# Splitting the diagonal score blocks of the self-attention pair loop into two ordered row-half steps

A Trainium2 kernel in raw Bass, reviewed for correctness before it was run.

## The reference

~~~python
import numpy as np
import jax
import jax.numpy as jnp
def _softmax(x, axis=-1):
    return jax.nn.softmax(x, axis=axis)
def _gelu(x):
    return jax.nn.gelu(x, approximate=True)
def _silu(x):
    return jax.nn.silu(x)
def _sigmoid(x):
    return jax.nn.sigmoid(x)
def _layernorm(x, axis=-1, eps=1e-05):
    m = jnp.mean(x, axis=axis, keepdims=True)
    v = jnp.var(x, axis=axis, keepdims=True)
    return (x - m) / jnp.sqrt(v + eps)
def _scatter_add(tgt, idx, src, axis=0):
    return tgt.at[idx].add(src)
def _segment_sum(src, seg, n):
    return jax.ops.segment_sum(src, seg, n)
kernel_name = 'mk_decoder_preln_d1_seqx_r8_2435d9'
def setup_inputs(seed: int=0):
    np.random.seed(seed)
    _w = jnp.asarray
    def _rec_inputs():
        import jax
        import jax.numpy as jnp
        _rk = jax.random.key(seed)
        x = -0.0003929 + 0.9999 * jax.random.normal(jax.random.fold_in(_rk, 1), (1, 1024, 128), jnp.float32)
        _lenS = 1024 - jax.random.randint(jax.random.fold_in(_rk, 7), (1,), 0, max(1, 1024 // 4) + 1, jnp.int32)
        _lenS2 = 6404 - jax.random.randint(jax.random.fold_in(_rk, 8), (1,), 0, max(1, 6404 // 4) + 1, jnp.int32)
        _ctx_1024P = jax.random.normal(jax.random.fold_in(_rk, 11), (1, 16, 128), jnp.float32)
        _ctx_1024c = jax.random.dirichlet(jax.random.fold_in(_rk, 511), 0.3 * jnp.ones((16,), jnp.float32), (1, 6404))
        _ctx_1024t = jnp.einsum('bsk,bkd->bsd', _ctx_1024c, _ctx_1024P)
        _ctx_1024t = _ctx_1024t * jax.lax.rsqrt(jnp.mean(jnp.square(_ctx_1024t)) + 1e-12) * 0.953939
        ctx_1024 = 2.81802e-05 + 1.00001 * (_ctx_1024t + 0.3 * jax.random.normal(jax.random.fold_in(_rk, 611), (1, 6404, 128), jnp.float32))
        _validS = jnp.arange(1024)[None, :] < _lenS[:, None]
        _validS2 = jnp.arange(6404)[None, :] < _lenS2[:, None]
        _causal = jnp.tril(jnp.ones((1024, 1024), dtype=bool))
        mask_BxSxS2_ik0 = jnp.where(jnp.broadcast_to(_validS2[:, None, :], (1, 1024, 6404)), 0, 1).astype(jnp.int32)
        return (x, ctx_1024, mask_BxSxS2_ik0)
    x, ctx_1024, mask_BxSxS2_ik0 = _rec_inputs()
    def _L0_attn_setup():
        import jax, jax.numpy as jnp
        import numpy as np
        import math
        B, S, D = (4, 256, 128)
        H = 16
        HD = D // H
        DL = 32
        LAMBDA_DECAY = 0.01
        key = jax.random.key(seed)
        ks = jax.random.split(key, 8)
        sc = lambda fan_in: 1.0 / math.sqrt(fan_in)
        return {'x': jax.random.normal(ks[0], (B, S, D), dtype=jnp.float32), 'W_q': jax.random.normal(ks[1], (D, D), dtype=jnp.float32) * sc(D), 'W_k': jax.random.normal(ks[2], (D, D), dtype=jnp.float32) * sc(D), 'W_v': jax.random.normal(ks[3], (D, D), dtype=jnp.float32) * sc(D), 'W_o': jax.random.normal(ks[4], (D, D), dtype=jnp.float32) * sc(D), 'W_down_kv': jax.random.normal(ks[5], (D, DL), dtype=jnp.float32) * sc(D), 'W_up_k': jax.random.normal(ks[6], (DL, D), dtype=jnp.float32) * sc(DL), 'W_up_v': jax.random.normal(ks[7], (DL, D), dtype=jnp.float32) * sc(DL)}
    _L0_attn_all = _L0_attn_setup()
    _L0_attn_in = {k: v for k, v in _L0_attn_all.items() if k in ('W_q', 'W_k', 'W_v', 'W_o', 'W_down_kv', 'W_up_k', 'W_up_v')}
    del _L0_attn_all
    def _L0_xattn_setup():
        import jax, jax.numpy as jnp
        import numpy as np
        NEG = -1000000.0
        key = jax.random.key(seed)
        k1, k2, k3, k4, k5 = jax.random.split(key, 5)
        B, Lq, Lm, Din, Dout = (8, 256, 256, 128, 128)
        query = jax.random.normal(k1, (B, Lq, Din), dtype=jnp.float32)
        memories = jax.random.normal(k2, (B, Lm, Dout), dtype=jnp.float32)
        mask = jax.random.randint(k3, (B, Lq, Lm), 0, 2, dtype=jnp.int32)
        bound = 1.0 / np.sqrt(Din)
        W = jax.random.uniform(k4, (Dout, Din), minval=-bound, maxval=bound, dtype=jnp.float32)
        b = jax.random.uniform(k5, (Dout,), minval=-bound, maxval=bound, dtype=jnp.float32)
        return {'query': query, 'memories': memories, 'mask': mask, 'W': W, 'b': b}
    _L0_xattn_all = _L0_xattn_setup()
    _L0_xattn_in = {k: v for k, v in _L0_xattn_all.items() if k in ('W', 'b')}
    del _L0_xattn_all
    def _L0_ffn_setup():
        import jax, jax.numpy as jnp
        import numpy as np
        BLOCK = 16
        _GRID = jnp.array([0.0, 0.5, 1.0, 1.5, 2.0, 3.0, 4.0, 6.0], dtype=jnp.float32)
        _MID = jnp.array([0.25, 0.75, 1.25, 1.75, 2.5, 3.5, 5.0], dtype=jnp.float32)
        def fp4_quant_dequant(x):
            shape = x.shape
            xb = x.reshape(shape[:-1] + (shape[-1] // BLOCK, BLOCK))
            scale = jnp.max(jnp.abs(xb), axis=-1, keepdims=True) / 6.0
            scale = jnp.maximum(scale, jnp.float32(1e-12))
            xn = xb / scale
            idx = jnp.searchsorted(_MID, jnp.abs(xn))
            q = _GRID[idx] * jnp.sign(xn) * scale
            return q.reshape(shape)
        def fp4_linear(x, w):
            xq = fp4_quant_dequant(x)
            wq = fp4_quant_dequant(w)
            return jnp.einsum('bsk,nk->bsn', xq, wq)
        key = jax.random.key(seed)
        k1, k2, k3, k4 = jax.random.split(key, 4)
        H, I = (128, 352)
        x = jax.random.normal(k1, (4, 512, H), dtype=jnp.float32)
        w_gate = jax.random.normal(k2, (I, H), dtype=jnp.float32) * 0.02
        w_up = jax.random.normal(k3, (I, H), dtype=jnp.float32) * 0.02
        w_down = jax.random.normal(k4, (H, I), dtype=jnp.float32) * 0.02
        return {'x': x, 'w_gate': w_gate, 'w_up': w_up, 'w_down': w_down}
    _L0_ffn_all = _L0_ffn_setup()
    _L0_ffn_in = {k: v for k, v in _L0_ffn_all.items() if k in ('w_gate', 'w_up', 'w_down')}
    del _L0_ffn_all
    return {'x': x, 'ctx_1024': ctx_1024, 'mask_BxSxS2_ik0': mask_BxSxS2_ik0, 'L0_attn_W_q': _L0_attn_in['W_q'], 'L0_attn_W_k': _L0_attn_in['W_k'], 'L0_attn_W_v': _L0_attn_in['W_v'], 'L0_attn_W_o': _L0_attn_in['W_o'], 'L0_attn_W_down_kv': _L0_attn_in['W_down_kv'], 'L0_attn_W_up_k': _L0_attn_in['W_up_k'], 'L0_attn_W_up_v': _L0_attn_in['W_up_v'], 'L0_xattn_W': _L0_xattn_in['W'], 'L0_xattn_b': _L0_xattn_in['b'], 'L0_ffn_w_gate': _L0_ffn_in['w_gate'], 'L0_ffn_w_up': _L0_ffn_in['w_up'], 'L0_ffn_w_down': _L0_ffn_in['w_down']}
def reference(x, ctx_1024, mask_BxSxS2_ik0, L0_attn_W_q, L0_attn_W_k, L0_attn_W_v, L0_attn_W_o, L0_attn_W_down_kv, L0_attn_W_up_k, L0_attn_W_up_v, L0_xattn_W, L0_xattn_b, L0_ffn_w_gate, L0_ffn_w_up, L0_ffn_w_down):
    import jax
    import jax.numpy as jnp
    def _L0_attn_ref(x, W_q, W_k, W_v, W_o, W_down_kv, W_up_k, W_up_v):
        import jax, jax.numpy as jnp
        import numpy as np
        import math
        B, S, D = (4, 256, 128)
        H = 16
        HD = D // H
        DL = 32
        LAMBDA_DECAY = 0.01
        b, s, d = x.shape
        q = x @ W_q
        k = x @ W_k
        v = x @ W_v
        latent_kv = (k + v) @ W_down_kv
        k_rec = (latent_kv @ W_up_k).reshape(b, s, H, HD).transpose(0, 2, 1, 3)
        v_rec = (latent_kv @ W_up_v).reshape(b, s, H, HD).transpose(0, 2, 1, 3)
        qh = q.reshape(b, s, H, HD).transpose(0, 2, 1, 3)
        scores = jnp.einsum('bhqd,bhkd->bhqk', qh, k_rec) / math.sqrt(d)
        t = jnp.arange(s, dtype=jnp.float32)
        decay = jnp.exp(-LAMBDA_DECAY * jnp.abs(t[:, None] - t[None, :]))
        scores = scores * decay[None, None, :, :]
        attn = jax.nn.softmax(scores, axis=-1)
        out = jnp.einsum('bhqk,bhkd->bhqd', attn, v_rec)
        out = out.transpose(0, 2, 1, 3).reshape(b, s, d)
        return out @ W_o
    def _L0_xattn_ref(query, memories, mask, W, b):
        import jax, jax.numpy as jnp
        import numpy as np
        NEG = -1000000.0
        q = jnp.einsum('bqi,oi->bqo', query, W) + b
        add_mask = (1.0 - mask.astype(q.dtype)) * NEG
        logits = jnp.einsum('bqd,bmd->bqm', q, memories) + add_mask
        weights = jax.nn.softmax(logits, axis=-1)
        out = jnp.einsum('bqm,bmd->bqd', weights, memories)
        return out
    def _L0_ffn_ref(x, w_gate, w_up, w_down):
        import jax, jax.numpy as jnp
        import numpy as np
        BLOCK = 16
        _GRID = jnp.array([0.0, 0.5, 1.0, 1.5, 2.0, 3.0, 4.0, 6.0], dtype=jnp.float32)
        _MID = jnp.array([0.25, 0.75, 1.25, 1.75, 2.5, 3.5, 5.0], dtype=jnp.float32)
        def fp4_quant_dequant(x):
            shape = x.shape
            xb = x.reshape(shape[:-1] + (shape[-1] // BLOCK, BLOCK))
            scale = jnp.max(jnp.abs(xb), axis=-1, keepdims=True) / 6.0
            scale = jnp.maximum(scale, jnp.float32(1e-12))
            xn = xb / scale
            idx = jnp.searchsorted(_MID, jnp.abs(xn))
            q = _GRID[idx] * jnp.sign(xn) * scale
            return q.reshape(shape)
        def fp4_linear(x, w):
            xq = fp4_quant_dequant(x)
            wq = fp4_quant_dequant(w)
            return jnp.einsum('bsk,nk->bsn', xq, wq)
        gate = fp4_linear(x, w_gate)
        y = fp4_linear(x, w_up)
        h = jax.nn.silu(gate) * y
        return fp4_linear(h, w_down)
    x = x + _L0_attn_ref(_layernorm(x, axis=-1), L0_attn_W_q, L0_attn_W_k, L0_attn_W_v, L0_attn_W_o, L0_attn_W_down_kv, L0_attn_W_up_k, L0_attn_W_up_v)
    x = x + _L0_xattn_ref(_layernorm(x, axis=-1), ctx_1024, mask_BxSxS2_ik0, L0_xattn_W, L0_xattn_b)
    x = x + _L0_ffn_ref(_layernorm(x, axis=-1), L0_ffn_w_gate, L0_ffn_w_up, L0_ffn_w_down)
    return x
_drawn_inputs = setup_inputs
def setup_inputs(seed=0):
    import zlib
    import numpy as np
    out = dict(_drawn_inputs(seed))
    spreads = {}
    factors = {'L0_ffn_w_gate': 8.0, 'L0_ffn_w_up': 8.0, 'L0_ffn_w_down': 8.0}
    for name, (base, spread) in spreads.items():
        noise = np.random.default_rng([zlib.crc32(name.encode()), seed]).standard_normal(out[name].shape)
        drawn = base * np.exp(spread * noise) if base else spread * noise
        out[name] = jnp.asarray(drawn.astype(out[name].dtype))
    for name, factor in factors.items():
        out[name] = (out[name] * factor).astype(out[name].dtype)
    return out
~~~

## The kernel before

This version failed with a data race:

~~~text
PsumBankConflict: PSUM bank conflict (core 0): PE WRITE(banks) and the earlier PE WRITE(banks) both use PSUM bank 2, partitions 0-31, and nothing orders them: the earlier instruction is PE instruction #199 and engine PE is only synchronized with PE instructions through #188. PSUM collision: two Tensor Engine matmuls from different row tiles (stationary operands at SBUF partitions 0 and 64, tiling mode 64x128) write the same PSUM bank quadrant (partitions 0-127 and 0-127) without ordering. The PE array runs different row tiles of one tiling mode concurrently; on trn2 this is NRT error 1004 (PSUM_COLLISION) at 4 or more fp32 columns per matmul and silently wrong sums at 1-2 columns. Order the two with a semaphore wait, or put them on different banks. (neuron-cc's scheduler fences such pairs, in a pass concourse does not run; Tile serializes the accesses to each PSUM bank.)
Prior Instruction I-4249 :  PE Matmult out=[dt.float32@banks_set+1152:[[4096, 128], [1, 128]]] in=[dt.bfloat16@operands_0_set+8704:[[16384, 63], [1, 128]], dt.bfloat16@operands_0_set+13312:[[16384, 63], [1, 128]]] start_tensor_calc=False stop_tensor_calc=True tile_size=(64, 128) tile_position=(0, 0) 
Current Instruction I-4250 :  PE Matmult out=[dt.float32@banks_set+1280:[[4096, 128], [1, 128]]] in=[dt.bfloat16@operands_0_set+1056768:[[16384, 63], [1, 128]], dt.bfloat16@operands_0_set+1060864:[[16384, 63], [1, 128]]] start_tensor_calc=False stop_tensor_calc=True tile_size=(64, 128) tile_position=(64, 0) 
~~~

Parts that the change does not touch are left out, as marked.

~~~python
from contextlib import ExitStack
import numpy as np
import concourse.bass as bass
from concourse import mybir
ALU = mybir.AluOpType
ACT = mybir.ActivationFunctionType
AX = mybir.AxisListType
F32 = mybir.dt.float32
BF16 = mybir.dt.bfloat16
I32 = mybir.dt.int32
F32R = mybir.dt.float32r
P = 128
BANK = 512
HEADS = 16
LAMBDA_DECAY = 0.01
NEG = -1000000.0
LN_EPS = 1e-5
BLOCK = 16
PARTS = 3
SLOTS = PARTS * (PARTS + 1) // 2
ONES_PAIR = 1.0 + 127.0 * 2.0 ** -16
ROW_HALF = 64
MATH_ROWS = 60
SHIFT_ROW = 60
FULL_ROWS = SHIFT_ROW + PARTS
HG = 4
HH = HG // 2
VW = 32
def decoder_layer(nc, x, ctx, mask, w_q, w_k, w_v, w_o, w_down_kv, w_up_k, w_up_v,
                  xw, xb, w_gate, w_up, w_down, out):
    S, D = x.shape[1], x.shape[2]
    S2 = ctx.shape[1]
    DL = w_down_kv.shape[1]
    FF = w_gate.shape[0]
    HD = D // HEADS
    NT = S // P
    NG = HEADS // HG
    NH = S // BANK
    TPB = BANK // P
    NK = -(-S2 // P)
    NKF = S2 // P
    KREM = S2 - NKF * P
    NC = -(-S2 // BANK)
    MP = 2 * BANK
    NMP = -(-S2 // MP)
    NF = -(-FF // P)
    SCALE = float(D) ** -0.5
    MID_TOKEN = S // 2
    ROUNDER = 1.5 * 2.0 ** 22
    TIE_DOWN = 1.0 - 2.0 ** -22
    NKW = FF // P
    assert FF > NKW * P
    assert D == P and HD == 8 and KREM > 0
    UNITS = HG * TPB
    BLKS = NH * NT
    PAIRS = NG * BLKS // 2
    PU = 2 * HG + 1
    MAX_LEAD = 7
    MEM_FRONT = 19
    SCALE_UNITS = (28, 36, 44)
    QUANT_PAIR = 3
    MEM_UNIT = 8
    MEM_LAG = 2
    EARLY_PAIR = PAIRS - 4
    EARLY_J = 4
    EARLY_MASKS = 6
    WARM_UP = 28
    KEEP_WARM = 4
    TAIL_NORM = 40
    TAIL_HIDDEN = 46
    LEAD = 7
    with ExitStack() as stack:
        def sb(name, shape, dt=F32):
            return stack.enter_context(nc.sbuf_tensor(name, shape, dt))
        def sem(name):
            return stack.enter_context(nc.semaphore(name))
        PS = stack.enter_context(nc.psum_tensor("banks", [P, 8, BANK], F32))
        k_scratch = nc.dram_tensor("key_parts", [2, SLOTS, HD, HEADS, S], BF16, kind="Internal").ap()
        q_scratch = nc.dram_tensor("query_parts", [2, NH, SLOTS, HD, HEADS, BANK], BF16, kind="Internal").ap()
# ... lines 80 to 96 left out
        EXP_W = 2 * BANK
        NE = -(-S2 // EXP_W)
        esum = sb("esum", [P, NT, NE]); rden = sb("rden", [P, NT])
        with ExitStack() as first_stack:
            def sb0(name, shape, dt=F32):
                return first_stack.enter_context(nc.sbuf_tensor(name, shape, dt))
# ... lines 103 to 113 left out
        NB = 2
        with ExitStack() as self_stack:
            def sb1(name, shape, dt=F32):
                return self_stack.enter_context(nc.sbuf_tensor(name, shape, dt))
# ... lines 118 to 122 left out
        OPB = 4 * HG * S // 2
# ... lines 124 to 129 left out
        NRING = 4
        mring = sb("mring", [P, NRING, MP], I32)
        mask_0 = sb("mask_0", [P, 3, BANK], I32)
        MEM_CUTS = (0, 13, 26, 39, NK)
        EM = NC + EARLY_MASKS
        assert NRING * MP == NT * HEADS * VW
        def operand(buf, which):
            return ops[buf][:, which, 0:HH, :]
        QL, KL, QU, KU = range(4)
        SPLIT_ORDER = (KL, QL, QU, KU)
        turn_of = SPLIT_ORDER.index
        def queries(buf, which, half):
            return ops[buf][:, which, 0:HH, :].rearrange("p h n -> p (h n)").rearrange(
                "p (a h n) -> p a h n", a=NH, h=HH)[:, half, :, :]
        KEY_SLOTS = (slice(1, 6, 2), slice(0, 5, 4), slice(2, 3))
        QUERY_SLOTS = (slice(0, 3), slice(3, 5), slice(5, 6))
        assert SLOTS == 6
        def row_half(r, rows):
            return slice(ROW_HALF * r, ROW_HALF * r + rows)
        def max_place(mu):
            r, m = mu % 2, mu % UNITS // 2
            return 2 * r + m // TPB, m % TPB
        def stores_of(w):
            return PARTS * (NH if w == QU else 1)
        def early_mask_room(n):
            i, w = n % EARLY_MASKS, chunk(n % NC)[1]
# ... lines 156 to 158 left out
        def early_slot(n, j):
            return (n - EARLY_PAIR) * PU + j - EARLY_J
        EARLY_SLOTS = (PAIRS - EARLY_PAIR) * PU - EARLY_J
        def early_rows(s):
# ... lines 163 to 166 left out
        def early_logits(s):
            c = -(-12 * (s - 12) // 19)
            return c if s >= 12 and c < NC and 12 + 19 * c // 12 == s else None
        def early_mask(n, j):
            return {(28, 4): 0, (28, 6): 1, (28, 8): 2, (29, 0): 3, (29, 2): 4, (29, 4): 5,
# ... lines 172 to 181 left out
            small = turnT[:, :, :].rearrange("p a n -> p (a n)").rearrange("p (w a n) -> p w a n", w=4, a=2)
            return [small[:, i, 0, 0:nb], small[:, i, 1, 0:nb]] + [
                a[:, 0:nb * BLOCK] for a in (wguT[:, :, :].rearrange("p a n -> p (a n)"),
                                             wdT[:, :, :].rearrange("p j n -> p (j n)"),
                                             hT[:, :, :].rearrange("p j n -> p (j n)"))]
        wk_sb, wv_sb, wdn_sb = decay[:, 0:D], decay[:, D:2 * D], decay[:, 2 * D:2 * D + DL]
        wuk_sb, wuv_sb = decay[0:DL, 3 * D:4 * D], decay[0:DL, 4 * D:5 * D]
        ident_n = qc_hi[:, 1, :]
        mem_back = oT[:, :, :].rearrange("p a (t d) -> p (a t) d", d=D)
        assert MEM_FRONT + NG * NH * BANK // D == NK
        def first_mem(k, rows):
            return mem_front[0:rows, k, :] if k < MEM_FRONT else mem_back[0:rows, k - MEM_FRONT, :]
        def spare_rows(b, w):
            return ops[b][:, w, 0:HH, :].rearrange("p h n -> p (h n)").bitcast(F32)
        flat = lambda a: a.rearrange("p a b -> p (a b)")
        e_minus, e_plus = flat(probs[:, 0:2, :]), flat(probs[:, 2:4, :])
        scaled = [probs[:, 4, :], probs[:, 5, :]]
        wq_dh, wuk_dh = probs[:, 6, 0:D], probs[0:DL, 6, D:2 * D]
        wkvT, wdnT = probs[:, 6, 2 * D:3 * D], probs[0:DL, 6, 3 * D:4 * D]
        w_lift, w_rec = probs[:, 7, 0:2 * D], probs[:, 7, 2 * D:4 * D]
        s_x = sem("x_loaded"); s_w = sem("weights_loaded"); s_wk = sem("kv_weights_loaded"); s_mem = [sem(f"mem_loaded_{i}") for i in range(4)]; s_mf = sem("first_mem_front_loaded"); s_mb = sem("first_mem_back_loaded"); s_fw = sem("ffn_loaded")
        s_ident = sem("ident_ready"); s_iota = sem("iota_ready"); s_iota2 = sem("iota_clamped")
        s_tab = sem("tables_ready"); s_spare = [sem(f"spare_rows_set_{b}") for b in range(NB)]; s_qz = sem("query_rows_cleared"); s_pool = sem("pool_chain"); s_idc = sem("identity_copy_ready")
        s_var = sem("variance_ready"); s_rstd = sem("rstd_ready"); s_xn = sem("xn_ready")
        s_wsum = sem("kv_weights_summed"); s_wl = sem("weights_laid_out")
        s_wp = sem("weight_product_psum"); s_wc = sem("weight_product_taken")
        s_xTp = sem("xT_psum"); s_xTc = sem("xT_taken"); s_kq = sem("kq_psum"); s_v = sem("v_psum"); s_vt = sem("v_taken")
        s_xwp = sem("xwT_psum"); s_xwc = sem("xwT_taken")
        s_scaled = sem("scaled_ready"); s_hi = sem("hi_ready"); s_rem = sem("remainder_ready")
        s_mid = sem("mid_ready"); s_lo = sem("lo_ready"); s_scr = [sem(f"scratch_written_{w}") for w in range(4)]
        s_op = [[sem(f"lower_operands_loaded_{b}") for b in range(NB)], [sem(f"upper_operands_loaded_{b}") for b in range(NB)]]
        s_scr0 = sem("first_half_written"); s_op0 = sem("first_half_operands_loaded"); s_mt = sem("memT_psum_ready"); s_mtc = sem("memT_psum_taken")
        s_vclear = sem("v_ext_cleared")
        dch = sem("vector_chain")
        s_mx = sem("max_scores_ready"); s_mxd = sem("max_scores_taken")
        s_mT = sem("maxT_ready"); s_sp = sem("shift_split"); s_sh = [sem("shift_loaded_0"), sem("shift_loaded_1")]
        s_st = sem("scoresT_ready"); s_p = sem("probs_ready"); s_sel = sem("diag_selected")
        s_pv = sem("pv_block_done"); s_pu = sem("pv_diag_done"); s_ot = sem("oT_taken")
        s_o1 = sem("o_rows_ready"); s_o2 = sem("attn_rows_ready"); s_o3 = sem("attnT_psum"); s_o4 = sem("attnT_ready")
        s_o5 = sem("wo_ready"); s_o6 = sem("x2_var_ready"); s_o7 = sem("x2_rstd_ready"); s_o8 = sem("x2n_ready")
        s_o9 = sem("x2nT_psum"); s_o10 = sem("x2nT_ready"); s_qb = sem("qc_biased"); s_q1 = sem("qc_psum"); s_q2 = sem("qc_ready")
        s_ql = sem("qc_low_ready"); s_mlo = sem("memT_low_ready"); s_mhi = sem("memT_high_ready"); s_mls = sem("memT_low_psum")
        s_mk = [sem(f"mask_loaded_{i}") for i in range(NRING)]
        s_me = [sem(f"early_mask_loaded_{i}") for i in range(EARLY_MASKS)]
        s_ma = sem("mask_added_ready"); s_mu = sem("mask_used")
        s_lg = sem("logits_ready"); s_lt = sem("logits_taken"); s_nm = sem("neg_max_ready")
        s_e = sem("exp_done"); s_pt = sem("pT_psum"); s_pc = sem("pT_ready"); s_ov = sem("pv_chunk_done")
        s_x3 = sem("x3_ready")
        s_fwq = sem("ffn_weight_quantized"); s_fsc = sem("ffn_weight_scales_ready"); s_fwt = sem("ffn_weightT_psum"); s_fwc = sem("ffn_weightT_taken")
        s_f1 = sem("x3_var_ready"); s_f2 = sem("x3_rstd_ready"); s_f3 = sem("xq_ready"); s_f4 = sem("xqT_psum")
        s_f5 = sem("xqT_ready"); s_f6 = sem("gate_up_ready"); s_f7 = sem("tanh_ready"); s_f8 = sem("hq_ready")
        s_f9 = sem("hqT_psum"); s_f10 = sem("hqT_ready"); s_f11 = sem("y_psum"); s_f12 = sem("y_ready"); s_fg = sem("gated_ready"); s_fh = sem("hidden_ready")
        s_out = sem("out_written")
        block = stack.enter_context(nc.Block())
        def unit(b, i):
            half, pair, odd = b // NT, b % NT // 2, b % 2
            head = 2 * (i // 2) + (i + odd) % 2
            on = i % 2 == 0
            return head, (half if on else 1 - half) * TPB + pair, half
        def max_slot(mu):
            return (mu + max(mu - 1, 0) // UNITS) % 2
        def rows_slot(hg):
            return (hg + 1) % 2
        NMASK = (NT - 1) * NMP - EARLY_MASKS // 2
        def mask_tile(n):
            return (n + EARLY_MASKS // 2) // NMP + 1
        def attn_turn(t, c):
            first = NC - LEAD + 1
            return (t + 3, c - first) if c >= first else (t + 2, c + NC - first)
        def chunk(c):
            return c * BANK, min(BANK, S2 - c * BANK)
        def tiles_of(c):
            return [(k, min(P, S2 - k * P)) for k in range(c * TPB, min((c + 1) * TPB, NK))]
        def logits_bank(n):
            return 4 + n % 2 if n < NC else n % 2
# ... lines 257 to 264 left out
        def _(sp):
# ... lines 266 to 269 left out
            def store_parts(w):
                if w in (KL, KU):
                    for part, ready in ((0, s_hi), (1, s_mid), (2, s_lo)):
                        sp.wait_ge(ready, NH * (turn_of(w) + 1))
# ... lines 274 to 276 left out
                for part, ready in ((0, s_hi), (1, s_mid), (2, s_lo)):
                    for half in range(NH):
# ... lines 279 to 281 left out
                        sp.dma_start(to, src.unsqueeze(1).broadcast_to(list(to.shape))).then_inc(
                            s_scr0 if w == QL and half == 0 else s_scr[w], 16)
            def load_operand(g, w):
                if g == 0:
                    sp.wait_ge(s_scr[w], 16 * stores_of(w))
                if g < NB:
                    sp.wait_ge(s_spare[g], 2 + 2 * g)
                if g == 0 and w in (QL, QU):
                    sp.wait_ge(s_qz, 2)
                for r in range(2):
# ... lines 292 to 295 left out
                    else:
                        rows = rows.rearrange("p h n -> p (h n)").rearrange("p (a m) -> p a m", a=NH)
                        src = q_scratch[w // 2, :, :, :, heads].rearrange("f a d h n -> (a d) f (h n)")
                    sp.dma_start(rows, src).then_inc(s_op0 if g == 0 and w == KL else s_op[w // 2][g % NB], 16)
            def load_first_queries(half):
                sp.wait_ge(s_spare[0], 2)
# ... lines 302 to 306 left out
                for r in range(2):
                    rows = queries(0, QL, half)[row_half(r, SLOTS * HD), :, :]
                    sp.dma_start(rows.rearrange("p h n -> p (h n)"),
                                 q_scratch[0, half, :, :, r * HH:(r + 1) * HH].rearrange("a d h n -> (a d) (h n)")).then_inc(
                                     s_op0 if half == 0 else s_op[0][0], 16)
            def load_mem(i):
# ... lines 313 to 357 left out
            for hg in range(3, NG * NH):
                if hg % NH == 1 and hg // NH + 1 < NG:
                    g = hg // NH + 1
                    sp.wait_ge(s_st, (g - 1) * PU * BLKS // 2)
                    for w in (KL, QL, QU, KU):
                        load_operand(g, w)
                load_shift(hg)
            sp.wait_ge(s_st, (NG - 1) * PU * BLKS // 2)
            sp.wait_ge(s_mxd, NG * NH * UNITS)
            for n in range(EM - 1):
                load_early_mask(n)
            sp.wait_ge(s_st, PAIRS * PU)
            load_mem(0)
            load_early_mask(EM - 1)
# ... lines 372 to 387 left out
        def _(pool):
# ... lines 389 to 400 left out
            pool.memset(spare_rows(0, KL), ONES_PAIR).then_inc(s_spare[0], 1)
            pool.memset(spare_rows(0, KU), ONES_PAIR).then_inc(s_spare[0], 1)
            pool.wait_ge(s_spare[0], 2)
            pool.wait_ge(s_var, 1)
# ... lines 405 to 461 left out
            for n in range(PAIRS):
                d0 = 2 * n % NT // 2 * P
                for j in (0, 2, 4, 6):
                    diag = probs[:, j, d0:d0 + P]
                    pool.wait_ge(s_p, n * PU + j + 1)
                    pool.affine_select(out=diag, in_=diag, compare_op=ALU.is_ge, fill=0.0, base=0,
                                       pattern=[[1, P]], channel_multiplier=-1).then_inc(s_sel, 1)
                    if early_mask(n, j) is not None:
                        early_mask_piece(early_mask(n, j))
                pool.wait_ge(s_p, (n + 1) * PU)
                upper = probs[:, 2 * HG + n % 2, :].rearrange("p (h q) -> p h q", h=HG)
                pool.affine_select(out=upper, in_=upper, compare_op=ALU.is_ge, fill=0.0, base=-1,
                                   pattern=[[0, HG], [-1, P]], channel_multiplier=1).then_inc(s_sel, 1)
                if 0 <= n - QUANT_PAIR < 21:
                    quantize_weight((n - QUANT_PAIR) // 7, (n - QUANT_PAIR) % 7)
# ... lines 477 to 499 left out
        def _(act):
# ... lines 501 to 522 left out
            def high_and_middle(w):
                for half in range(NH):
                    cols = slice(half * BANK, (half + 1) * BANK)
                    act.wait_ge(s_scaled, NH * turn_of(w) + half + 1)
                    act.activation(parts_sb[:, w, 0, cols], scaled[half], ACT.Copy).then_inc(s_hi, 1)
                for half in range(NH):
                    cols = slice(half * BANK, (half + 1) * BANK)
                    act.wait_ge(s_rem, NH * turn_of(w) + half + 1)
                    act.activation(parts_sb[:, w, 1, cols], scaled[half], ACT.Copy).then_inc(s_mid, 1)
            high_and_middle(KL)
            high_and_middle(QL)
# ... lines 534 to 582 left out
            for n in range(PAIRS):
                for j in range(PU):
                    u = n * PU + j
                    act.wait_ge(s_st, u + 1)
                    if j == 2 * HG and n >= 2:
                        act.wait_ge(s_pu, n - 1)
                    if j % HG == 0 and j < 2 * HG and n >= 1:
                        act.wait_ge(s_pv, 2 * n + j // HG - 1)
                    to = j if j < 2 * HG else 2 * HG + n % 2
                    act.activation(probs[:, to, :], PS[:, u % 3, :], ACT.Exp).then_inc(s_p, 1)
                    if j == 3 and n > 0 and n % (NT // 2) == 0:
                        take_oT(n // (NT // 2) - 1)
# ... lines 595 to 659 left out
        def _(dve):
# ... lines 661 to 668 left out
            dve.memset(spare_rows(0, QL), 0.0).then_inc(s_qz, 1)
            dve.memset(spare_rows(0, QU), 0.0).then_inc(s_qz, 1)
            dve.wait_ge(s_x, 16)
            for t in range(NT):
# ... lines 673 to 686 left out
            def scale_operand(w, half):
                b, scale = (2, SCALE) if w in (QL, QU) else (0, 1.0)
                e = e_minus if w in (QL, KU) else e_plus
                dve.wait_ge(s_kq, half + 1 + (NH if w in (QL, QU) else 0))
                if turn_of(w) > 0:
                    dve.wait_ge(s_lo, NH * turn_of(w) + half - 1)
# ... lines 693 to 695 left out
            for w in SPLIT_ORDER:
# ... lines 697 to 701 left out
                for half in range(NH):
                    cols = slice(half * BANK, (half + 1) * BANK)
                    dve.wait_ge(s_hi, NH * turn_of(w) + half + 1)
                    dve.tensor_tensor(scaled[half], scaled[half], parts_sb[:, w, 0, cols], ALU.subtract).then_inc(s_rem, 1)
                for half in range(NH):
                    cols = slice(half * BANK, (half + 1) * BANK)
                    dve.wait_ge(s_mid, NH * turn_of(w) + half + 1)
                    dve.tensor_tensor(parts_sb[:, w, 2, cols], scaled[half], parts_sb[:, w, 1, cols], ALU.subtract).then_inc(s_lo, 1)
            def max_unit(mu):
                hg, (h, j) = mu // UNITS, max_place(mu)
# ... lines 712 to 768 left out
            def masked(n):
# ... lines 770 to 776 left out
                elif n == 0:
                    dve.wait_ge(s_st, (NG - 1) * PU * BLKS // 2)
                elif n == NC:
                    dve.wait_ge(s_o1, NT)
# ... lines 781 to 789 left out
                if c == NC - 1:
                    dve.tensor_reduce(neg_max[:, t:t + 1], cmax[:, t % 2, :], axis=AX.X, op=ALU.max,
                                      negate=True).then_inc(s_nm, 1)
            def finish_tile(t):
                dve.wait_ge(s_e, NE * (t + 1))
# ... lines 795 to 799 left out
                dve.wait_ge(s_x3, t + 1)
            def quantize(dst, src, rows, nb, done, parts=(0, 1)):
                xs = src.rearrange("p (b k) -> p b k", k=BLOCK)
                sc, inv = f_small[0:rows, 0, 0:nb], f_small[0:rows, 1, 0:nb]
# ... lines 804 to 871 left out
        def _(pe):
            def mm(o, a, b, start=True, stop=True, alone=False):
                return pe.matmul(o, a, b, start=start, stop=stop, skip_group_check=alone)
            pe.wait_ge(s_ident, 1)
            def keep_warm(n, bank=3):
                for _ in range(n):
                    pe.transpose(PS[:, bank, 0:P], ident[:, :], ident[:, :])
            keep_warm(WARM_UP)
            pe.wait_ge(s_wsum, 1)
# ... lines 881 to 884 left out
            pe.wait_ge(s_wc, 1)
            mm(PS[:, 7, 0:D], wdnT, wuk_dh)
            mm(PS[:, 7, D:2 * D], wdnT, wuv_sb[:, :]).then_inc(s_wp, 1)
            keep_warm(KEEP_WARM)
            pe.wait_ge(s_wc, 2)
            mm(PS[:, 6, 0:2 * D], wkvT, w_lift).then_inc(s_wp, 1)
            keep_warm(KEEP_WARM)
            for t in range(NT):
                if t % TPB == 0:
                    pe.wait_ge(s_xn, t // TPB + 1)
                last = pe.transpose(PS[:, 4 + t // TPB, (t % TPB) * P:(t % TPB + 1) * P], xn[:, t, :], ident[:, :])
                if t % TPB == TPB - 1:
                    last.then_inc(s_xTp, 1)
            cols = lambda a, i: a[:, i * BANK:(i + 1) * BANK]
            pe.wait_ge(s_wc, 3)
            for i in range(NH):
                pe.wait_ge(s_xTc, i + 1)
                mm(PS[:, i, :], w_rec[:, 0:D], cols(xT, i)).then_inc(s_kq, 1)
            for i in range(NH):
                mm(PS[:, 2 + i, :], wq_dh, cols(xT, i)).then_inc(s_kq, 1)
            for t in range(NT):
                last = mm(PS[:, 6 + t // TPB, (t % TPB) * P:(t % TPB + 1) * P], xT[:, t * P:(t + 1) * P], w_rec[:, D:2 * D])
            last.then_inc(s_v, 1)
            pe.transpose(PS[:, 4, 0:P], xw_sb[:, :], ident[:, :]).then_inc(s_xwp, 1)
            def max_wait(mu):
                hg = mu // UNITS
                g = hg // NH
                if hg >= 1 and mu % UNITS == 1:
                    pe.wait_ge(s_mxd, mu)
                elif hg >= 1 and mu % UNITS == 2:
                    pe.wait_ge(s_sp, hg)
                elif mu >= 2:
                    pe.wait_ge(s_mxd, mu - 1)
                if mu % UNITS == 0 and hg % NH == 0:
                    if hg == 0:
                        pe.wait_ge(s_op0, 16 * 2 * 2)
                    else:
                        pe.wait_ge(s_op[0][g % NB], 16 * 2 * 2 * (g // NB + 1) - (16 * 2 if g % NB == 0 else 0))
                    pe.wait_ge(s_spare[g % NB], 2 + 2 * (g % NB))
                if mu == UNITS:
                    pe.wait_ge(s_op[0][0], 16 * 2)
            def max_half(mu, i):
                if i == 0:
                    max_wait(mu)
                hg, (h, j) = mu // UNITS, max_place(mu)
                ql, kl = queries(hg // NH % NB, QL, hg % NH), operand(hg // NH % NB, KL)
                rows = row_half(h // HH, MATH_ROWS)
                ins = mm(PS[:, 4 + 2 * max_slot(mu) + i, :], ql[rows, h % HH, j * P:(j + 1) * P],
                         kl[rows, h % HH, i * BANK:(i + 1) * BANK])
                if i == NH - 1:
                    ins.then_inc(s_mx, 1)
            def max_rows(g):
                pe.wait_ge(s_mxd, UNITS * (g + 1))
                pe.transpose(PS[0:UNITS, 4 + 2 * rows_slot(g), 0:P], row_max[:, g * UNITS:(g + 1) * UNITS], ident[:, :]).then_inc(s_mT, 1)
            def scores(n, j):
                u = n * PU + j
                gb = 2 * n + j // HG % 2
                g, b = gb // BLKS, gb % BLKS
                if j == 0 and gb % NT == 0:
                    hg = gb // NT
                    if b == 0:
                        pe.wait_ge(s_op[1][g % NB], 16 * 2 * 2 * (g // NB + 1))
                    pe.wait_ge(s_sh[hg % 2], 16 * 2 * PARTS * (hg // 2 + 1))
                if u >= 3:
                    pe.wait_ge(s_p, u - 2)
                bank = PS[:, u % 3, :]
                half = b // NT
                def side(kq, h, kt, cols, **more):
                    qs, ks = (QL, KL) if kq == "lower" else (QU, KU)
                    return mm(bank[:, cols] if kq != "diag" else bank[:, h * P:(h + 1) * P],
                              operand(g % NB, ks)[row_half(h // HH, FULL_ROWS), h % HH, kt * P:(kt + 1) * P],
                              queries(g % NB, qs, half)[row_half(h // HH, FULL_ROWS), h % HH, cols], **more)
                if j == 2 * HG:
                    kt = half * TPB + b % NT // 2
                    d0 = kt % TPB * P
                    for h in range(HG):
                        last = side("diag", h, kt, slice(d0, d0 + P), start=(h == 0), alone=True)
                elif j % 2 == 1:
                    h, kt, _ = unit(b, j % HG)
                    last = side("lower" if kt < half * TPB else "upper", h, kt, slice(0, BANK))
                else:
                    h, kt, _ = unit(b, j % HG)
                    d0 = kt % TPB * P
                    last = side("lower", h, kt, slice(d0, BANK))
                    if d0 > 0:
                        last = side("upper", h, kt, slice(0, d0), start=False, alone=True)
                last.then_inc(s_st, 1)
            def pv(gb):
                g, b = gb // BLKS, gb % BLKS
                pe.wait_ge(s_p, gb // 2 * PU + gb % 2 * HG + HG)
                pe.wait_ge(s_sel, gb // 2 * 5 + gb % 2 * 2 + 2)
                if b % NT == 0 and gb > 0:
                    pe.wait_ge(s_ot, gb // NT)
                for i in range(HG):
                    h, kt, _ = unit(b, i)
                    last = pe.matmul(PS[h * VW:(h + 1) * VW, 3, :], v_ext[:, kt, g * HG + h, :],
                                     probs[:, (gb % 2) * HG + i, :], start=(b % NT == 0), stop=(b % NT == NT - 1),
                                     skip_group_check=True)
                last.then_inc(s_pv, 1)
            def pv_diag(n):
                g, b = 2 * n // BLKS, 2 * n % BLKS
                kt = b // NT * TPB + b % NT // 2
                d0 = kt % TPB * P
                pe.wait_ge(s_sel, (n + 1) * 5)
                for h in range(HG):
                    last = pe.matmul(PS[h * VW:(h + 1) * VW, 3, d0:d0 + P], v_ext[:, kt, g * HG + h, :],
                                     probs[:, 2 * HG + n % 2, h * P:(h + 1) * P], start=False, stop=True, skip_group_check=True)
                last.then_inc(s_pu, 1)
            def mem_tiles(c):
                if c == 0:
                    pe.wait_ge(s_mf, 16)
                if c == MEM_FRONT // TPB:
                    pe.wait_ge(s_mb, 32)
                if c >= 4:
                    pe.wait_ge(s_mlo, c - 3)
                for k, kw in tiles_of(c):
                    j = k % TPB
                    last = pe.matmul(PS[:, c % 4, j * P:j * P + kw], first_mem(k, kw), ident[0:kw, 0:kw],
                                     start=(j == 0), stop=True, is_transpose=True, skip_group_check=True)
                last.then_inc(s_mt, 1)
            def mem_rest(c):
                k0, kw = chunk(c)
                pe.wait_ge(s_mhi, c + 1)
                pe.matmul(PS[:, c % 4, 0:kw], ident_n, memT_hi[:, k0:k0 + kw], start=False, stop=True,
                          skip_group_check=True).then_inc(s_mls, 1)
            pe.wait_ge(s_vt, 1)
            pe.wait_ge(s_xwc, 1)
            pe.wait_ge(s_idc, 1)
            pe.wait_ge(s_tab, 3)
            def max_turn(mu, steps=range(NH)):
                behind = mu % UNITS if mu >= UNITS else UNITS
                if behind == 1 and mu < NG * NH * UNITS + UNITS:
                    if 0 in steps:
                        max_rows(mu // UNITS - 1)
# ... lines 1019 to 1021 left out
                if mu < NG * NH * UNITS:
                    for m in range(first, last + 1):
                        for i in range(NH):
                            if i in steps or (first < last and 0 in steps):
                                max_half(m, i)
            def attn_rows(t):
                if t % TPB == 0:
                    pe.wait_ge(s_ot, NG * NH - NH + t // TPB + 1)
                if t == 0:
                    pe.wait_ge(s_mxd, NG * NH * UNITS)
# ... lines 1032 to 1042 left out
            def attn_step(t, c):
# ... lines 1044 to 1048 left out
                if c == 2:
                    pe.wait_ge(s_o4, t + 1)
                    mm(PS[:, 6, P:2 * P], turnT[:, 0, :], wo_sb[:, :]).then_inc(s_o5, 1)
                if c == 5:
                    pe.wait_ge(s_o8, t + 1)
                    pe.transpose(PS[:, 6, 2 * P:3 * P], xn[:, t, :], ident[:, :]).then_inc(s_o9, 1)
                if c == 6:
                    pe.wait_ge(s_o10, t + 1)
                    mm(PS[:, 6, 3 * P:4 * P], xwT[:, :], turnT[:, 1, :]).then_inc(s_q1, 1)
            def logits(n):
                t, c = n // NC, n % NC
                if n in (NC, NC + 1):
                    pe.wait_ge(s_p, PAIRS * PU)
                elif n >= 2:
                    pe.wait_ge(s_lt, n - 1)
                if c == 0:
                    pe.wait_ge(s_ql, t + 1)
                k0, kw = chunk(c)
                bank = PS[:, logits_bank(n), 0:kw]
                qh, ql = qc_hi[:, t % 2, :], qc_lo[:, t % 2, :]
                mh, ml = memT_hi[:, k0:k0 + kw], memT_lo[:, k0:k0 + kw]
                mm(bank, qh, mh, stop=False)
                mm(bank, qh, ml, start=False, stop=False)
                mm(bank, ql, mh, start=False).then_inc(s_lg, 1)
            def early(n, j):
                s = early_slot(n, j)
# ... lines 1075 to 1082 left out
                step = mu - MEM_UNIT
                if 0 <= step < NC:
                    mem_tiles(step)
                if MEM_LAG <= step < NC + MEM_LAG:
                    mem_rest(step - MEM_LAG)
            pe.wait_ge(s_mlo, NC)
            for n in range(PAIRS):
                mu = UNITS + MAX_LEAD + 4 * n
                scores(n, 0)
                early(n, 0)
                max_turn(mu, (0,))
                scores(n, 1)
                early(n, 1)
                max_turn(mu, (1,))
                if n > 0:
                    pv(2 * n - 1)
                scores(n, 2)
                early(n, 2)
                max_turn(mu + 1, (0,))
                scores(n, 3)
                early(n, 3)
                max_turn(mu + 1, (1,))
                if n > 0:
                    pv_diag(n - 1)
                scores(n, 4)
                early(n, 4)
                max_turn(mu + 2, (0,))
                scores(n, 5)
                early(n, 5)
                max_turn(mu + 2, (1,))
                scores(n, 6)
                early(n, 6)
                max_turn(mu + 3, (0,))
                pv(2 * n)
                scores(n, 7)
                early(n, 7)
                max_turn(mu + 3, (1,))
                scores(n, 8)
                early(n, 8)
            pv(NG * BLKS - 1)
            pv_diag(PAIRS - 1)
            def probs_T(t, c):
                n = t * NC + c
                if n >= 2:
                    pe.wait_ge(s_pc, n - 1)
                pe.wait_ge(s_e, t * NE + c * BANK // EXP_W + 1)
                for k, kw in tiles_of(c):
                    j = k % TPB
                    last = pe.transpose(PS[0:kw, 2 + n % 2, j * P:(j + 1) * P],
                                        logits_sb(t)[:, k * P:k * P + kw], ident[:, :])
                last.then_inc(s_pt, 1)
            def pv_chunk(n):
                t, c = n // NC, n % NC
                pe.wait_ge(s_pc, n + 1)
                if t == 0:
                    piece = min(tiles_of(c)[-1][0] // MEM_CUTS[1], 3)
                    pe.wait_ge(s_mem[piece], 32 if piece == 3 else 16)
                if c == 0 and t >= 2:
                    pe.wait_ge(s_x3, t - 1)
                for k, kw in tiles_of(c):
                    j = k % TPB
                    last = mm(PS[:, 4 + t % 2, 0:D], pT[0:kw, n % 3, j * P:(j + 1) * P], mem[0:kw, k, :],
                              start=(k == 0), stop=(k == NK - 1))
                last.then_inc(s_ov, 1)
            def ffn_weight(n):
                pe.wait_ge(s_fwq, 3)
                if n == 0:
                    pe.wait_ge(s_o2, NT)
                if n >= 1:
                    pe.wait_ge(s_fwc, n)
                if n < 2 * NF:
                    rows = min(P, FF - (n % NF) * P)
                    last = pe.transpose(PS[:, 7, 0:rows], wg_raw[0:rows, n, :], ident[0:rows, 0:rows])
                else:
                    for j in range(NF):
# ... lines 1158 to 1160 left out
            def ffn_step(t, c):
# ... lines 1162 to 1168 left out
                if c == 4:
                    pe.wait_ge(s_f5, t + 1)
                    mm(PS[:, 7, 0:FF], xqT[:, :], wguT[:, 0, :]).then_inc(s_f6, 1)
                    if t == NT - 1:
                        mm(PS[:, up_bank(t), 0:FF], xqT[:, :], wguT[:, 1, :]).then_inc(s_f6, 1)
                if c == 6 and t < NT - 1:
                    pe.wait_ge(s_fg, t + 1)
                    mm(PS[:, up_bank(t), 0:FF], xqT[:, :], wguT[:, 1, :]).then_inc(s_f6, 1)
                if c == 9:
                    pe.wait_ge(s_f8, t + 1)
# ... lines 1179 to 1182 left out
                if c == 10:
                    for j in range(NF):
                        if t == NT - 1:
                            pe.wait_ge(s_f10, t + 1 + j)
                        elif j == 0:
                            pe.wait_ge(s_f10, t + 1)
                        w = min(P, FF - j * P)
# ... lines 1190 to 1217 left out
_INS = ["x", "ctx_1024", "mask_BxSxS2_ik0", "L0_attn_W_q", "L0_attn_W_k", "L0_attn_W_v", "L0_attn_W_o",
        "L0_attn_W_down_kv", "L0_attn_W_up_k", "L0_attn_W_up_v", "L0_xattn_W", "L0_xattn_b",
        "L0_ffn_w_gate", "L0_ffn_w_up", "L0_ffn_w_down"]
def kernel(**inputs):
# ... lines 1222 to 1225 left out
    for name in _INS:
        a = np.ascontiguousarray(inputs[name])
        arrays[f"in_{name}"] = a
        args.append(nc.dram_tensor(f"in_{name}", a.shape, mybir.dt.from_np(a.dtype), kind="ExternalInput").ap())
    shape = inputs["x"].shape
    out = nc.dram_tensor("out_0", shape, F32, kind="ExternalOutput").ap()
# ... lines 1232 to 1235 left out
~~~

## The change

The four diagonal blocks of a pair share one PSUM bank, but heads 0–1 have their operands at partitions 0–62 and heads 2–3 at partitions 64–126. The change computes them in two steps, one per row half, and orders the second step after the first with a new semaphore, `s_dg`. The first step is issued one place earlier, ahead of a maximum-score half unit, so that TensorE has other work while the first step completes.

~~~diff
--- before.py
+++ after.py
@@ -214,9 +214,9 @@
         s_vclear = sem("v_ext_cleared")
         dch = sem("vector_chain")
         s_mx = sem("max_scores_ready"); s_mxd = sem("max_scores_taken")
         s_mT = sem("maxT_ready"); s_sp = sem("shift_split"); s_sh = [sem("shift_loaded_0"), sem("shift_loaded_1")]
-        s_st = sem("scoresT_ready"); s_p = sem("probs_ready"); s_sel = sem("diag_selected")
+        s_st = sem("scoresT_ready"); s_dg = sem("first_diagonal_scores"); s_p = sem("probs_ready"); s_sel = sem("diag_selected")
         s_pv = sem("pv_block_done"); s_pu = sem("pv_diag_done"); s_ot = sem("oT_taken")
         s_o1 = sem("o_rows_ready"); s_o2 = sem("attn_rows_ready"); s_o3 = sem("attnT_psum"); s_o4 = sem("attnT_ready")
         s_o5 = sem("wo_ready"); s_o6 = sem("x2_var_ready"); s_o7 = sem("x2_rstd_ready"); s_o8 = sem("x2n_ready")
         s_o9 = sem("x2nT_psum"); s_o10 = sem("x2nT_ready"); s_qb = sem("qc_biased"); s_q1 = sem("qc_psum"); s_q2 = sem("qc_ready")
@@ -935,9 +935,28 @@
                     ins.then_inc(s_mx, 1)
             def max_rows(g):
                 pe.wait_ge(s_mxd, UNITS * (g + 1))
                 pe.transpose(PS[0:UNITS, 4 + 2 * rows_slot(g), 0:P], row_max[:, g * UNITS:(g + 1) * UNITS], ident[:, :]).then_inc(s_mT, 1)
+            def diagonal_scores(n, r):
+                u = n * PU + 2 * HG
+                g, b = 2 * n // BLKS, 2 * n % BLKS
+                half = b // NT
+                kt = half * TPB + b % NT // 2
+                d0 = kt % TPB * P
+                if r == 0:
+                    pe.wait_ge(s_p, u - 2)
+                else:
+                    pe.wait_ge(s_dg, n + 1)
+                rows = row_half(r, FULL_ROWS)
+                for h in range(HH):
+                    last = mm(PS[:, u % 3, (r * HH + h) * P:(r * HH + h + 1) * P],
+                              operand(g % NB, KU)[rows, h, kt * P:(kt + 1) * P],
+                              queries(g % NB, QU, half)[rows, h, d0:d0 + P], start=(r == 0 and h == 0), alone=True)
+                last.then_inc(s_dg if r == 0 else s_st, 1)
             def scores(n, j):
+                if j == 2 * HG:
+                    diagonal_scores(n, 1)
+                    return
                 u = n * PU + j
                 gb = 2 * n + j // HG % 2
                 g, b = gb // BLKS, gb % BLKS
                 if j == 0 and gb % NT == 0:
@@ -950,17 +969,12 @@
                 bank = PS[:, u % 3, :]
                 half = b // NT
                 def side(kq, h, kt, cols, **more):
                     qs, ks = (QL, KL) if kq == "lower" else (QU, KU)
-                    return mm(bank[:, cols] if kq != "diag" else bank[:, h * P:(h + 1) * P],
+                    return mm(bank[:, cols],
                               operand(g % NB, ks)[row_half(h // HH, FULL_ROWS), h % HH, kt * P:(kt + 1) * P],
                               queries(g % NB, qs, half)[row_half(h // HH, FULL_ROWS), h % HH, cols], **more)
-                if j == 2 * HG:
-                    kt = half * TPB + b % NT // 2
-                    d0 = kt % TPB * P
-                    for h in range(HG):
-                        last = side("diag", h, kt, slice(d0, d0 + P), start=(h == 0), alone=True)
-                elif j % 2 == 1:
+                if j % 2 == 1:
                     h, kt, _ = unit(b, j % HG)
                     last = side("lower" if kt < half * TPB else "upper", h, kt, slice(0, BANK))
                 else:
                     h, kt, _ = unit(b, j % HG)
@@ -1115,8 +1129,9 @@
                 max_turn(mu + 3, (0,))
                 pv(2 * n)
                 scores(n, 7)
                 early(n, 7)
+                diagonal_scores(n, 0)
                 max_turn(mu + 3, (1,))
                 scores(n, 8)
                 early(n, 8)
             pv(NG * BLKS - 1)
~~~

## The check

The check is the build for the chip, then a run in the instruction-level simulator with its race detector on. The run must end, and the outputs must be finite and agree with the reference within bounds. The ways it can end:

A. it passes
B. a data race: two accesses to the same memory (SBUF, PSUM or DRAM) that nothing orders, a PSUM bank conflict among them
C. a semaphore race: a wait that different increments can meet, or an increment or clear that is not ordered with a wait and can change what the wait sees
D. deadlock or hang: instructions wait on each other for ever, whether the build finds the cycle, the simulator stops, or the run times out
E. NaN or inf turns up in an output or on the way
F. wrong values: finite, but they differ from the reference by more than the check allows
G. a read of memory that was never written or still holds another tile's data, or an access out of bounds
H. the build refuses the kernel: no space, an operand or instruction that the hardware rules do not allow, or a check of the builder such as low-precision accumulation
I. the chip stops the program with an error

## The review, before the run

**What failed before.** In the old diagonal unit, heads 1 and 2 wrote bank 2 from row tiles 0 and 64 with nothing between them. The Trainium skill's PSUM page says that different row tiles may not write one bank × quadrant at once, and that software must order them.

**The new order.**
- `diagonal_scores(n, 0)` issues heads 0 and 1, both on row tile 0, and its last matmul increments `s_dg`.
- `diagonal_scores(n, 1)` begins with `pe.wait_ge(s_dg, n + 1)`, then issues heads 2 and 3 on row tile 64.
- There is one increment per pair, 32 in all, and the n-th wait asks for exactly n+1. Only TensorE increments or waits on it, so no other increment can satisfy the wait.
- The increment sits on a matmul, so it marks completion.

**Bank reuse.** PU is 9, so the bank is j % 3 and the diagonal (j = 8) uses bank 2.
- Its previous user is j = 5. The r = 0 step waits `s_p >= u - 2 = 9n + 6`, so ScalarE has finished reading unit 5.
- The next user is unit 2 of pair n+1. It waits `s_p >= 9(n+1)`, so the diagonal Exp is done.
- That Exp waits `s_st >= u + 1`, incremented only by the r = 1 step. It therefore cannot read a half-filled bank.
- Between the two steps only `max_turn(mu + 3, (1,))` runs, and it writes banks 4–7.

**Written bits.** `start=(r == 0 and h == 0)` clears the whole bank's bits once, over all four quadrants. The other three matmuls find clear bits in disjoint 128-column ranges and overwrite. A second start at r = 1 is correctly absent.

**Indices.** The column is `(r * HH + h) * P`, which is head r·2+h. This matches the `h * P` that `pv_diag` reads. `g`, `b`, `kt`, `d0`, `KU` and `QU` agree with the removed branch, since j = 8 gave gb = 2n.

**Counts.** `s_st` still rises nine times per pair, in unit order. The waits of SP, DVE and ScalarE, such as `(g - 1) * PU * BLKS // 2`, keep their meaning. Operand set g−2 is overwritten only after its last r = 1 step, which follows its r = 0 step.

**Deadlock.** The earlier wait needs Exp of unit 5, whose scores are already issued. Exp at j = 4 needs `s_pv >= 2n`, meaning `pv(2n - 1)`, issued after unit 1. `take_oT` needs `pv_diag(n - 1)`, issued after unit 3. Neither depends on the maximum half unit that now follows the wait.

**Other row-tile pairs.**
- Even units issue "lower" then "upper" for one head, so both use one row tile. Units u and u+3 are ordered through `s_p`.
- Maximum units 16 and 17 share slot 0 with different r, and unit 17 waits `s_mxd >= 17`. Unit 18 takes the `max_rows(0)` slot and waits `s_sp >= 1`. Units 32–35 repeat this with the slots swapped.
- `pv` uses all 128 rows and separate output quadrants of bank 3.

**Initialisation.** Key spare rows are ones and query spare rows are zeros, and both sets are waited for. The maxima read 60 rows, so the shift DMAs into rows 60–62 do not touch what they read.

**Numerics.** The diagonal products and their operands are unchanged.

**Least trust.** The earlier run stopped at pair 0, so later groups, operand reloads, shift loads and the early cross-attention work are not shown to pass with row halves. Some of that code, including the `early` body and part of `max_turn`, is not shown. The visible counts hold: for example, `s_op[0][0]` reaches 32 + 64 = 96 for g = 2, as waited.

Chances: A 75%, B 9%, C 2%, D 3%, E 1%, F 7%, G 1%, H 1%, I 1%.

Forecast: A.

## The result

The version failed with a data race.

~~~text
PsumBankConflict: PSUM bank conflict (core 0): PE WRITE(banks) and the earlier DVE WRITE(banks) both use PSUM bank 5, partitions 0-31, and nothing orders them: the earlier instruction is DVE instruction #135 and engine PE is only synchronized with DVE instructions through #134. Two engines may not access one 2048-byte PSUM bank within the same 32-partition quadrant at the same time, reads included and whether or not their bytes overlap (here partitions 0-127 on DVE and 0-127 on PE): the bank is one single-ported RAM per partition and the hardware does not arbitrate. On trn2 the NEFF runs to completion and NRT reports TRAINIUM_NC_ERROR_TYPE_PSUM_COLLISION (NRT_EXEC_COMPLETED_WITH_ERR, code 1004), a colliding read can return corrupted data and a colliding Activation or DVE write is mostly dropped; measured for every pairing of a PE write, an Activation read or write and a DVE read or write in one block, clean across quadrants and across banks. Order the two with a semaphore wait, or put them on different banks. (neuron-cc's scheduler fences such pairs, in a pass concourse does not run; Tile serializes the accesses to each PSUM bank.)
Prior Instruction I-2583 : DVE TENSOR_TENSOR_REDUCE_MULT_MAX wait:S[max_scores_ready]>=35 out=[dt.float32@banks_set+2048:[[4096, 128], [1, 1024]], dt.float32@row_max_set+33:[[128, 128], [1, 1]]] in=[dt.float32@banks_set+2048:[[4096, 128], [1, 1024]], dt.float32@decay_set+768:[[1920, 128], [1, 1024]], -300000000000000000000000000000000000000, 1] isa_opcode=174 verify=True op_name=TENSOR_TENSOR_REDUCE_MULT_MAX rd1_en=True subdim=0 shape=CustomDveShape.TTSS imm2=0.0 row=1 perf_max=0 stateful=False 
Current Instruction I-4375 :  PE Matmult out=[dt.float32@banks_set+2560:[[4096, 128], [1, 512]]] in=[dt.bfloat16@operands_1_set+4608:[[16384, 60], [1, 512]], dt.bfloat16@operands_1_set+128:[[16384, 60], [1, 128]]] start_tensor_calc=True stop_tensor_calc=True tile_size=(64, 128) tile_position=(0, 0)  update:S[max_scores_ready]++1
~~~

## The repair

A later version passed the same check. Against the failing version:

~~~diff
--- before.py
+++ after.py
@@ -1030,19 +1030,19 @@
                 if behind == 1 and mu < NG * NH * UNITS + UNITS:
                     if 0 in steps:
                         max_rows(mu // UNITS - 1)
                     return
                 first = mu - 1 if behind in (2, 3) else mu
                 last = mu - 1 if behind == 2 else mu
                 if mu < NG * NH * UNITS:
                     for m in range(first, last + 1):
                         for i in range(NH):
-                            if i in steps or (first < last and 0 in steps):
+                            if (0 if first < last else i) in steps:
                                 max_half(m, i)
             def attn_rows(t):
                 if t % TPB == 0:
                     pe.wait_ge(s_ot, NG * NH - NH + t // TPB + 1)
                 if t == 0:
                     pe.wait_ge(s_mxd, NG * NH * UNITS)
                     pe.wait_ge(s_sp, NG * NH)
                 elif t < 4:
                     pe.wait_ge(s_o2, t)
~~~

## Why

**The fault** lies in `max_turn`, which the change did not touch. The line is:

`if i in steps or (first < last and 0 in steps):`

It sits inside `for m in range(first, last + 1)` and `for i in range(NH)`. The repair's context shows `first = mu - 1 if behind in (2, 3) else mu` and `last = mu - 1 if behind == 2 else mu`. So `first < last` holds only when `behind == 3`, a catch-up turn that covers two units.

In the pair loop, one turn is called twice, with `(0,)` and then with `(1,)`. On a catch-up turn the first call issues both halves of both units, half 1 through the second clause. The second call matches `i in steps` for i = 1 and issues half 1 of both units again. A call with the default `steps=range(NH)` issues each half once.

**Counting it out.** UNITS is 4 · 4 = 16, and the loop starts at `mu = UNITS + MAX_LEAD + 4 * n` = 23 + 4n. The first turn with mu % 16 = 3 is mu = 35, the first turn of n = 3.
- `max_turn(35, (0,))` issues units 34 and 35, halves 0 and 1 of each.
- `scores(3, 1)` and `early(3, 1)` follow.
- `max_turn(35, (1,))` issues `max_half(34, 1)` again, and would then issue `max_half(35, 1)` again.

`max_slot(34)` is (34 + 33 // 16) % 2 = 0, so half 1 goes to bank 4 + 0 + 1 = 5, the bank in the message. The message's operands agree. The DVE instruction waits for `S[max_scores_ready]>=35`, which makes it the reduction of unit 34 over banks 4 and 5. The TensorE matmul writes `banks_set+2560`, which is bank 5.

A DVE instruction that waits for the first copy of this half is the *earlier* party to the conflict. The matmul must therefore be the second copy.

**Why nothing orders it.** `max_half` calls `max_wait` only when `i == 0`, and the duplicate has i = 1. The last such wait before it is that of unit 35, `s_mxd >= 34`, which covers units 0 to 33. This agrees with "only synchronized with DVE instructions through #134". The wait that covers unit 34, `s_mxd >= 35`, belongs to unit 36 and comes later.

The duplicates also increment `s_mx` a second time, so later DVE waits could pass before their own scores were complete. That consequence was not run.

Turns 51, 67, 83, 99 and 115 satisfy the same condition, at n = 7, 11, 15, 19 and 23. The run stopped at the first case.

**The diagonal split** is not involved. The conflict comes at n = 3, after both steps of the diagonals of pairs 0 to 2. The previous version had the same condition, but its run stopped earlier, on the diagonal conflict.

**The repair** is the single line `if (0 if first < last else i) in steps:`. On a catch-up turn everything is issued when 0 is in `steps`, and the `(1,)` call issues nothing. Other turns, and calls with the default `steps`, behave as before. Each half is issued once and `s_mx` again rises once per unit, so this cures the fault and does not merely silence the check. Nothing else differs, and that version passed.

## On a chip

It could do harm, if the two accesses overlap in time. The Trainium skill's PSUM page says that TensorE and VectorE accesses to one bank and quadrant at the same time raise `PSUM_COLLISION` (status 1004), with corrupted reads and mostly dropped VectorE writes. By the code, the surplus `s_mx` increments could also let later maxima be taken too early; that is not run.

## The review in hindsight

The diagonal analysis stands: the run went through three pairs of it without complaint. The fault was in code that the change left alone.

The step that went wrong is "Units 32–35 repeat this with the slots swapped." The slots do swap, but the review assumed that each half of those units is issued once. It checked the waits of `max_wait` without listing which calls reach it. Units 32–35 fall inside the pair loop, where each turn is called with `(0,)` and then `(1,)`.

The printed line `if i in steps or (first < last and 0 in steps):` was enough to raise the question. Put `steps = (1,)` and i = 1 into it, and the first clause is true even when the `(0,)` call has already issued that half. The assignments of `first` and `last` were left out, but the condition itself shows that a turn can cover more than one unit.

"Between the two steps only `max_turn(mu + 3, (1,))` runs, and it writes banks 4–7" was right: that turn is numbered 26 + 4n, which never leaves remainder 3 modulo 16, so it is not a catch-up turn.

The review did note rightly that the earlier run had stopped at pair 0, so later code was unproven. It still gave B only 9%.

## What to carry to other kernels

When a unit of work is split over several calls by a step argument, list for every combination of special case and step which pieces are issued, and check that each piece is issued exactly once. A special case that does everything in the first step must also do nothing in the others. If the wait is attached to only one piece, a second copy of another piece can run unguarded and, where that piece increments a semaphore, adds surplus increments. When a fix removes an early failure, review the unchanged code after the old stopping point as if it were new.
